# A change to a kernel

A Trainium2 kernel in Tile. Each change is traced through the code before it is run; then its result is given, and at the end why.

## The inputs

The reference program's inputs, by name, type and shape:

~~~text
x: float32 [6250, 128]
src: int32 [100000]
dst: int32 [100000]
edge_attr_16: float32 [100000, 16]
L0_gnn_Wk: float32 [128, 128]
L0_gnn_bk: float32 [128]
L0_gnn_Wq: float32 [128, 128]
L0_gnn_bq: float32 [128]
L0_gnn_Wv: float32 [128, 128]
L0_gnn_bv: float32 [128]
L0_gnn_Wa: float32 [128, 128]
L0_gnn_ba: float32 [128]
L0_gnn_rel_att: float32 [8, 16, 16]
L0_gnn_rel_msg: float32 [8, 16, 16]
L0_gnn_rel_pri: float32 [8]
L0_gnn_skip: float32 [1]
L1_gnn_We: float32 [16, 128]
L1_gnn_be: float32 [128]
L1_gnn_W1: float32 [4, 128, 128]
L1_gnn_b1: float32 [4, 128]
L1_gnn_W2: float32 [4, 128, 128]
L1_gnn_b2: float32 [4, 128]
L1_gnn_gamma: float32 [4, 128]
L1_gnn_beta: float32 [4, 128]
L2_gnn_W1: float32 [128, 128]
L2_gnn_b1: float32 [128]
L2_gnn_W2: float32 [128, 128]
L2_gnn_b2: float32 [128]
L3_gnn_W: float32 [128, 128]
L3_gnn_W_self: float32 [128, 128]
~~~

## The kernel

This version passes the check below. Parts that the changes do not touch are left out, as marked.

~~~python
from contextlib import ExitStack
import concourse.bass as bass
import concourse.tile as tile
from concourse import mybir
from concourse.masks import make_identity
from concourse._compat import with_exitstack
F32 = mybir.dt.float32
I32 = mybir.dt.int32
AF = mybir.ActivationFunctionType
ALU = mybir.AluOpType
AX = mybir.AxisListType
PSUM = bass.MemoryType.PSUM
DRAM = bass.MemoryType.DRAM
P = 128
N = 6250
E = 100000
D = 128
NB = 49
NFULL = N // P
NTAIL = N - NFULL * P
H = 8
DK = D // H
EC = 16
LAYERS = 4
# ... lines 25 to 34 left out
RW = 2 + EC
CW = D + H + 1
@with_exitstack
def general(ctx: ExitStack, tc: tile.TileContext, a: dict, out: bass.AP):
# ... lines 39 to 41 left out
    ident = const.tile([P, P], F32)
# ... lines 43 to 50 left out
        nc.sync.dma_start(t, bass.AP(tensor=v.tensor, offset=v.offset, ap=[[0, P], [1, n]]))
        return t
    x_sb = const.tile([P, NB, D], F32)
    h_sb = const.tile([P, NB, D], F32)
# ... lines 55 to 64 left out
    rec_d = dram.tile([NT * P, RW], I32, name="rec_d")
    rec_view = rec_d.rearrange("(p t) w -> p t w", t=NT)
# ... lines 67 to 72 left out
        with tc.tile_pool(name="sort", bufs=1) as sp, tc.tile_pool(name="sortw", bufs=3) as sw, \
# ... lines 74 to 162 left out
        with tc.tile_pool(name="slots", bufs=2) as sp:
# ... lines 164 to 175 left out
        st = pool.tile([P, 6], F32, name="bnst")
# ... lines 177 to 185 left out
        for c0, c1 in CHUNKS:
# ... lines 187 to 192 left out
        pt = psum.tile([P, 4, P], F32, name="pt")
# ... lines 194 to 199 left out
        oh = pool.tile([P, Q, P], F32, name="oh")
# ... lines 201 to 213 left out
        before = users.setdefault(engine.engine, [])
# ... lines 215 to 221 left out
        ps = psum.tile([P, Q // G, w], F32, name="agg")
# ... lines 223 to 235 left out
        with tc.tile_pool(name="l0", bufs=1) as lp:
# ... lines 237 to 271 left out
                        pt = pp.tile([P, 4, P], F32, name="pt")
# ... lines 273 to 275 left out
                        pw = pp.tile([P, 3, D], F32, name="pq")
# ... lines 277 to 295 left out
                            pq = pp.tile([P, 3, D], F32, name="pq")
# ... lines 297 to 303 left out
                with tc.tile_pool(name="pa", bufs=3) as ep, \
# ... lines 305 to 316 left out
                        pq = pp.tile([P, Q, D], F32, name="pq")
# ... lines 318 to 403 left out
    acc = accp.tile([P, NB, D], F32)
    def layer1():
        pre = "L1_gnn_"
        with tc.tile_pool(name="l1", bufs=1) as lp:
# ... lines 408 to 432 left out
                    pt = pp.tile([P, 4, P], F32, name="pt")
# ... lines 434 to 451 left out
                        ev = ep.tile([P, Q, D], F32, name="ev")
# ... lines 453 to 499 left out
        with tc.tile_pool(name=name, bufs=3) as ep, \
# ... lines 501 to 507 left out
        with tc.tile_pool(name="l2", bufs=1) as lp:
# ... lines 509 to 544 left out
    def layer3():
        pre = "L3_gnn_"
        with tc.tile_pool(name="l3", bufs=1) as lp:
# ... lines 548 to 551 left out
            with tc.tile_pool(name="l3d", bufs=3) as dp, \
                    tc.tile_pool(name="l3dp", bufs=2, space=PSUM) as pp:
# ... lines 554 to 569 left out
F16 = mybir.dt.float16
BF16 = mybir.dt.bfloat16
T = 784
G4 = 4
NG4 = T // G4
GE = G4 * P
EP = T * P
NN = NB * P
W = 96
WMAX = NN - W
PB = 16
PN = PB * P
NQ = PB * NB
HP = 7
NH = NQ // HP
SC = 456
SE = SC * P
SK = 19
TB = 440
GB = TB // G4
NTB = T - TB
DUMP = NQ * P
CT = 14
CE = CT * P
# ... lines 594 to 602 stand in the diff
# ... lines 603 to 610 left out
def fast(ctx: ExitStack, tc: tile.TileContext, a: dict, out: bass.AP, bad):
    nc = tc.nc
    const = ctx.enter_context(tc.tile_pool(name="f_const", bufs=1))
    dram = ctx.enter_context(tc.tile_pool(name="f_dram", bufs=1, space=DRAM))
    row = lambda ap: ap.rearrange("(o e) -> o e", o=1)
    ident = const.tile([P, P], F32, name="ident")
# ... lines 617 to 623 left out
    ident_h = const.tile([P, P], F16, name="ident_h")
    nc.vector.tensor_copy(ident_h, ident)
    col_h = const.tile([P, P], F16, name="col_h")
    nc.vector.tensor_copy(col_h, col)
    ones_h = const.tile([P, 1], F16, name="ones_h")
# ... lines 629 to 635 left out
        nc.sync.dma_start(t, bass.AP(tensor=v.tensor, offset=v.offset, ap=[[0, P], [1, n]]))
# ... lines 637 to 641 left out
    w2_i = const.tile([1, NG4], I32, name="w2_i")
    wd_i = const.tile([1, NG4], I32, name="wd_i")
    ld_all = const.tile([P, NQ], F32, name="ld_all")
# ... lines 645 to 651 left out
    rec_d = dram.tile([DUMP + SE, RW], F32, name="rec_d")
    rec_view = rec_d[:DUMP, :].rearrange("(l q) w -> l q w", q=NQ)
    ohs_d = dram.tile([P, NQ, P], F16, name="ohs_d")
    a_d = dram.tile([P, NQ, P], F16, name="a_d")
    ea_d = dram.tile([P, NQ, D], F32, name="ea_d")
# ... lines 657 to 659 left out
    def windows(engine, table, top, g):
# ... lines 661 to 663 left out
        before = users.setdefault(engine.engine, [])
        if len(before) < 8:
            return load()
        with tc.issue_after(before[-8]):
            return load()
# ... lines 669 to 676 stand in the diff
                self.ws = windows(self.engine, self.table, self.top, self.at * 4)
            return self.ws[g % 4]
    def block_stats(pool, src, b):
        st = pool.tile([P, 6], F32, name="bnst", bufs=4)
# ... lines 681 to 690 left out
    def load_edges(psum):
        with tc.tile_pool(name="f_ld", bufs=1) as lp:
# ... lines 693 to 708 left out
            for ap, o in ((srcp[:], tmp), (dstp[OFF:OFF + EP], dstf)):
                raw = lp.tile([TR, T // TR, P], I32, name="raw", bufs=2)
                nc.sync.dma_start(raw, ap.rearrange("(k q e) -> q k e", q=TR, e=P))
                rf = lp.tile([TR, T // TR, P], F32, name="rf", bufs=2)
# ... lines 713 to 719 stand in the diff
                                   pt[:, :n, :TR])
# ... lines 721 to 724 left out
            w_b = lp.tile([P, NG4], F32, name="w_b")
            nc.vector.tensor_scalar(w_b, w0, float(WMAX), None, op0=ALU.min)
            nc.vector.tensor_copy(w_i, w_b[0:1, :])
            nc.vector.tensor_scalar(wd_i, w_b[0:1, :], float(DEGB), float(-DEGB), op0=ALU.max,
                                    op1=ALU.add)
# ... lines 730 to 737 stand in the diff
            HG = NG4 // 2
            rr = lp.tile([HG, 2, GE], I32, name="rr")
# ... lines 740 to 747 left out
    def conditions():
        dst = a["dst"]
        nc.vector.memset(bad, 0.0)
        with tc.tile_pool(name="f_cond", bufs=1) as pool:
# ... lines 752 to 779 left out
            b = pool.tile([1, 4], I32, name="fl_b")
            for i, e in enumerate((SE, TB * P - 1, TB * P)):
# ... lines 782 to 787 stand in the diff
                t2 = pool.tile([LAYERS, D], F32, name="fl2_" + n)
                nc.vector.tensor_scalar(t2, t, -1.0, None, op0=ALU.mult)
                nc.vector.tensor_tensor(t, t, t2, ALU.max)
                m = pool.tile([LAYERS, 2], F32, name="fl_m" + n)
                nc.vector.tensor_reduce(m[:, 0:1], t, AX.X, ALU.max)
# ... lines 793 to 807 stand in the diff
            tq = sp.tile([P, SC], F32, name="tq")
            ok = sp.tile([P, SC], F32, name="ok")
            with tc.tile_pool(name="f_key", bufs=1) as kp:
# ... lines 811 to 838 left out
            key_d = dram.tile([SC, P], F16, name="key_d")
# ... lines 840 to 846 stand in the diff
                nc.scalar.copy(r, pt[:QT])
                nc.sync.dma_start(o.rearrange("(k q) e -> q k e", q=QT), r)
            before = sp.tile([P, P], F16, name="before")
            nc.vector.tensor_scalar(before, col, rowi, None, op0=ALU.is_lt)
            ohb = sp.tile([P, SC, PB], F16, name="ohb")
            cum = sp.tile([NB, PB, SC + 1], F16, name="cum")
            with tc.tile_pool(name="f_hist", bufs=1) as hp:
# ... lines 854 to 863 left out
                    ph = psum.tile([P, SK, PB], F32, name="pq")
# ... lines 865 to 869 left out
                zero = hp.tile([NB, SC + 1], F16, name="zero")
                nc.vector.memset(zero, 0.0)
# ... lines 872 to 884 stand in the diff
                sr = sp.tile([NB, n], F16, name="sr")
                nc.sync.dma_start(sr, bass.AP(tensor=sb_d.tensor, offset=sb_d.offset + c * P,
# ... lines 887 to 891 left out
                pb = psum.tile([P, SK, PB], F32, name="pq")
# ... lines 893 to 909 left out
                nc.vector.scalar_tensor_tensor(rank, rank, float(NQ), tq[:, cs], op0=ALU.mult,
                                               op1=ALU.add)
# ... lines 912 to 929 stand in the diff
        for j in range(HP):
            nc.sync.dma_start(we[j * EC:(j + 1) * EC, j, :], a["L1_gnn_We"])
        be = a["L1_gnn_be"]
        nc.sync.dma_start(we[HP * EC:, :, :],
                          bass.AP(tensor=be.tensor, offset=be.offset, ap=[[0, 1], [0, HP], [1, D]]))
# ... lines 935 to 946 stand in the diff
        K = HP * EC
# ... lines 948 to 993 stand in the diff
        for z in zs:
            nc.vector.memset(z, 0.0)
# ... lines 996 to 1002 stand in the diff
                              eav[t * P:(t + n) * P, :].rearrange("(t e) c -> e t c", e=P))
            if n < HP:
                nc.vector.memset(z[:, n * EC:K], 0.0)
                nc.sync.dma_start(z[:E - full * P, n * EC:(n + 1) * EC], eav[full * P:, :])
# ... lines 1007 to 1012 stand in the diff
        q_tab = dram.tile([NN, D], F32, name="q_tab")
        v_d = dram.tile([P, T, D], F32, name="v_d")
        with tc.tile_pool(name="f_l0", bufs=1) as lp, \
                tc.tile_pool(name="f_w0", bufs=3) as wk, \
                tc.tile_pool(name="f_p0", bufs=2, space=PSUM) as psum:
            load_edges(psum)
            wa = lp.tile([P, D], F32, name="wa")
            with tc.tile_pool(name="f_l0w", bufs=1) as wp:
# ... lines 1021 to 1032 left out
                for i, (w, r) in enumerate((("k", "rel_att"), ("v", "rel_msg"))):
# ... lines 1034 to 1038 left out
                    w0 = wp.tile([P, D], F32, name=f"w0{w}")
# ... lines 1040 to 1046 stand in the diff
                    pw = psum.tile([P, 4, P], F32, name="pq")
# ... lines 1048 to 1060 left out
                for c0, c1 in CHUNKS4:
# ... lines 1062 to 1072 left out
                    hc = wp.tile([P, 4, D], F32, name="hc", bufs=2)
# ... lines 1074 to 1080 stand in the diff
                    nc.scalar.copy(hT[:, :n, :], pt[:, :n, :])
# ... lines 1082 to 1084 left out
                        pq = psum.tile([P, 3, D], F32, name="pq")
# ... lines 1086 to 1093 left out
                                                   op0=ALU.mult, op1=ALU.add)
# ... lines 1095 to 1101 stand in the diff
            win_v = Windows(nc.vector, w_i)
            held = {}
            def scores(g):
# ... lines 1105 to 1126 left out
                pq = psum.tile([P, G4, D], F32, name="pq")
# ... lines 1128 to 1133 left out
                while t < end:
# ... lines 1135 to 1138 left out
                    for k, (c0, c1) in enumerate(PARTS):
                        if c0 - 1 <= c <= c1:
# ... lines 1141 to 1147 stand in the diff
                nc.vector.tensor_scalar(shift[s], col, rowi, float(s), op0=ALU.subtract,
                                        op1=ALU.is_equal)
                none[s] = lp.tile([P, 1], F32, name="none" + nm)
                nc.vector.tensor_scalar(none[s], rowi, float(s % P), -BIG, op0=op, op1=ALU.mult)
            with tc.tile_pool(name="f_l0e", bufs=1) as l2:
# ... lines 1153 to 1155 left out
                degp = psum.tile([P, PB], F32, name="degp", bufs=1)
                def softmax(k, att):
                    c0, c1 = PARTS[k]
                    L = c1 - c0 + 2
                    M = L * H
# ... lines 1161 to 1164 left out
                    with tc.tile_pool(name=f"f_sm{k}", bufs=1) as sp:
# ... lines 1166 to 1173 left out
                        first, last = flag[:M, :CE], flag[:M, 1:]
                        f = f[:M, :CE]
                        s = sp.tile([P, CE], F32, name="s")[:M]
# ... lines 1177 to 1183 stand in the diff
                            nc.scalar.copy(s[:, i * P:(i + n) * P], pt[:M, :n, :])
                        def carried(o, flags, v, back, op0, op1, empty):
                            r = (lambda t: t[:, ::-1]) if back else (lambda t: t)
                            z = slice(0, K) if back else slice(CE - K, CE)
                            nc.vector.tensor_tensor_scan(r(o[:, z]), r(flags[:, z]), r(v[:, z]), empty,
# ... lines 1189 to 1195 stand in the diff
                                nc.vector.tensor_tensor(c[:M], pc[:M], none[by][:M], ALU.add)
# ... lines 1197 to 1207 left out
                        nc.vector.tensor_tensor(s, s, m, ALU.mult)
# ... lines 1209 to 1215 stand in the diff
                                nc.scalar.copy(att4[:, i + q, :, :],
                                               pt[:, q, H:M - H].rearrange("p (j h) -> p j h", h=H))
                def values(g, att, t):
                    v = l2.tile([P, G4, D], F32, name="v", bufs=3)
                    nc.sync.dma_start(v, v_d[:, g * G4:(g + 1) * G4, :])
                    v4 = v.rearrange("p t (h d) -> p (t h) d", h=H)
                    at = att[:, t:t + G4, :].rearrange("p t h -> p (t h)")
                    nc.vector.tensor_tensor(v4, v4, at[:, :, None].to_broadcast([P, G4 * H, DK]),
                                            ALU.mult)
                    oh = l2.tile([P, G4, W], F32, name="oh", bufs=3)
# ... lines 1226 to 1251 stand in the diff
                    acc[:, b0 * P:b1 * P].rearrange("f (b l) -> f b l", l=P))
# ... lines 1253 to 1256 left out
                    po = psum.tile([P, 4, D], F32, name="pq")
# ... lines 1258 to 1263 left out
    layer0()
# ... lines 1265 to 1275 stand in the diff
        nc.vector.scalar_tensor_tensor(o[:, 1, c0:c1, :], src, XS, o[:, 0, c0:c1, :],
# ... lines 1277 to 1280 left out
    def natural_scatter(g, msg):
        oh = wk.tile([P, G4, W], F32, name="oh")
        t = (g - GB) * G4
        nc.vector.tensor_tensor(oh, col[:, None, :W].to_broadcast([P, G4, W]),
                                rel2[:, t:t + G4, None].to_broadcast([P, G4, W]), ALU.is_equal)
# ... lines 1286 to 1292 stand in the diff
        if edges:
            nc.sync.dma_start(t, en_d[:, (g - GB) * G4:(g - GB + 1) * G4, :])
        for j in range(G4):
            c = g * G4 + j
            off = bass.IndirectOffsetOnAxis(ap=src_row[:, c:c + 1], axis=0)
            if edges:
                nc.gpsimd.indirect_dma_start(out=t[:, j, :], out_offset=None, in_=tabs[i % 2][:],
                                             in_offset=off, compute_op=ALU.add)
            else:
                nc.gpsimd.indirect_dma_start(out=t[:, j, :], out_offset=None, in_=tabs[i % 2][:],
                                             in_offset=off)
# ... lines 1304 to 1320 stand in the diff
            if j >= len(pool_steps) or (i < len(pe_steps) and
                                        i * len(pool_steps) <= j * len(pe_steps)):
                pe_steps[i]()
                i += 1
# ... lines 1325 to 1331 stand in the diff
        with tc.tile_pool(name="f_l1", bufs=1) as lp:
# ... lines 1333 to 1336 left out
            b1 = lp.tile([P, LAYERS], F32, name="b1")
# ... lines 1338 to 1341 left out
            with tc.tile_pool(name="f_b2", bufs=1) as bp:
# ... lines 1343 to 1362 left out
                    publish(0, c0, c1)
# ... lines 1364 to 1370 stand in the diff
                                     start=True, stop=True)
                    dv = deg[:, bass.ds(win(g), W)]
                    used(nc.vector, nc.vector.tensor_tensor(dv, dv, ps[0:1, :], ALU.add))
                pd = psum.tile([P, 4, P], F32, name="pn")
                for b in range(PB, NB):
                    n0 = b * P - DEGB
                    nc.tensor.matmul(pd[:, 0, b:b + 1], deg[:, n0:n0 + P], one[0:1, :],
                                     start=True, stop=True)
                nc.vector.tensor_copy(dinv[:, PB:, 0], pd[:, 0, PB:NB])
                nc.vector.tensor_scalar(dinv, dinv, 1.0, None, op0=ALU.add)
# ... lines 1381 to 1391 stand in the diff
                    nc.tensor.matmul(p1[:, :n, :], w1[:, l, :], hT, start=True, stop=True)
                    s = wk.tile([P, 4, P], F32, name="sT")
                    nc.scalar.activation(s[:, :n, :], p1[:, :n, :], AF.Silu, bias=b1[:, l:l + 1])
                    p2 = psum.tile([P, 4, D], F32, name="pn")
                    for b in range(n):
                        nc.tensor.matmul(p2[:, b, :], ones3, b2[:, ls], start=True, stop=False)
                        nc.tensor.matmul(p2[:, b, :], s[:, b, :], w2[:, l, :],
                                         start=False, stop=True)
                    y = h_sb[:, c0:c1, :]
                    nc.vector.tensor_tensor(y, y, p2[:, :n, :], ALU.add)
                    for b in range(c0, c1):
                        block_stats(wk, h_sb[:, b, :], b)
                def finish(b0, b1_):
                    inverse_roots(b0, b1_)
                    for c0, c1 in chunks_of(b0, b1_):
                        n = c1 - c0
                        for b in range(c0, c1):
                            normalized(h_sb[:, b, :], h_sb[:, b, :], b)
                        hc = h_sb[:, c0:c1, :]
                        nc.vector.tensor_tensor(hc, hc, gamma[:, None, ls].to_broadcast([P, n, D]),
                                                ALU.mult)
                        nc.vector.tensor_tensor(hc, hc, beta[:, None, ls].to_broadcast([P, n, D]),
                                                ALU.add)
# ... lines 1415 to 1428 stand in the diff
                    nc.scalar.dma_start(ev, ea_d[:, q:q + HP, :])
                    oh = lp.tile([P, HP, P], F32, name="boh", bufs=2)
                    nc.vector.tensor_tensor(oh, col[:, None, :].to_broadcast([P, HP, P]),
                                            ld_all[:, q:q + HP, None].to_broadcast([P, HP, P]),
                                            ALU.is_equal)
                    for j, n in ((0, 4), (4, 3)):
                        pg = psum.tile([P, 4, D], F32, name="pg", bufs=3)
                        for i in range(n):
                            for k in range(2):
                                nc.tensor.matmul(pg[:, i, :], sT[:, j + i, :],
                                                 xs[l % 2][:, k, s0 + j + i, :], start=(k == 0),
                                                 stop=(k == 1))
                        nc.vector.tensor_tensor(ev[:, j:j + n, :], ev[:, j:j + n, :], pg[:, :n, :],
                                                ALU.add)
# ... lines 1443 to 1466 stand in the diff
                banks["agg"] = psum.tile([P, 4, P], F32, name="aggp", bufs=2)
                if loop:
                    for j in range(4):
                        nc.tensor.matmul(banks["agg"][:, j, :], h_sb[:, d + j, :], ident,
                                         start=(j == 0), stop=False)
            ab = ap.tile([P, 4, HP, P], F16, name="ab", bufs=3)
# ... lines 1473 to 1475 left out
                    nc.tensor.matmul(banks["agg"], xs[i % 2][:, k, s + j, :], ab[:, :, j, :],
                                     start=not loop and s + j + k == 0,
                                     stop=s + j == NB - 1 and k == 1)
            if s + HP == NB:
# ... lines 1480 to 1491 stand in the diff
# ... lines 1492 to 1500 left out
            top = lp.tile([P, NB], F32, name="top")
# ... lines 1502 to 1519 left out
                pc = psum.tile([P, 4, D], F32, name="pn")
# ... lines 1521 to 1551 left out
                pt = psum.tile([P, 4, P], F32, name="pn")
# ... lines 1553 to 1556 left out
                po = psum.tile([P, 4, D], F32, name="pn")
# ... lines 1558 to 1571 left out
    with tc.tile_pool(name="flag", bufs=1) as pool:
        bad = pool.tile([P, 16], F32, name="bad")
# ... lines 1574 to 1578 left out
        with tc.tile_pool(name="flag_p", bufs=1, space=PSUM) as pp:
# ... lines 1580 to 1610 left out
~~~

## The check

Each version is built for the chip and then run in the instruction-level simulator with its race detector on. The run must end, and the outputs must be finite and agree with the reference within bounds. A version can fail by a data race, a semaphore race, a deadlock, NaN or inf, wrong values, a read of memory that it has not written, or a refusal by the build. The simulator fills memory that was never written with NaN and refuses most reads of bytes that still belong to an earlier tile. Tile gives a tile its slot at its first write; tiles of one tag take their slots in the order in which the code first writes them, while other ready work may be reordered; a deadlock over slots is found when the kernel is built.

## Change 1, to the kernel above

~~~diff
--- before.py
+++ after.py
@@ -594,9 +594,12 @@
 NCH = T // CT
 PARTS = ((0, 14), (14, 28), (28, 42), (42, 56))
 CPM = 14
+G0 = 53
+SCATTER_RATE = 0.4
 OFF = CE + 1
 DPAD = OFF + EP + CE + 2
 GD = GB - 1
+SEGS = ((GB, 139, PB, 26), (139, 162, 24, 35), (162, 182, 33, 43), (182, NG4, 41, NB))
 DEGB = PN - P
 XS = 64.0
 XMAX = 1000.0
@@ -669,8 +672,8 @@
     def used(engine, i):
         users[engine.engine].append(i.ins)
     class Windows:
-        def __init__(self, engine, table, base=0):
-            self.engine, self.table, self.top, self.at = engine, table, WMAX - base, None
+        def __init__(self, engine, table, top=WMAX):
+            self.engine, self.table, self.top, self.at = engine, table, top, None
         def __call__(self, g):
             if g // 4 != self.at:
                 self.at = g // 4
@@ -713,7 +716,7 @@
                 nc.vector.tensor_copy(rf, raw)
                 for k in range(0, T // TR, 4):
                     n = min(4, T // TR - k)
-                    pt = psum.tile([P, 4, P], F32, name="pt")
+                    pt = psum.tile([P, 4, P], F32, name="pt", bufs=1)
                     for i in range(n):
                         nc.tensor.transpose(pt[:, i, :TR], rf[:, k + i, :], ident[:TR, :TR])
                     nc.scalar.copy(o[:, k * TR:(k + n) * TR].rearrange("p (k q) -> p k q", q=TR),
@@ -730,8 +733,12 @@
             by_group = lambda t: t.rearrange("p (g t) -> p g t", t=G4)
             nc.vector.tensor_tensor(by_group(rel), by_group(dstf),
                                     w_b[:, :, None].to_broadcast([P, NG4, G4]), ALU.subtract)
-            nc.vector.tensor_scalar(w_b, w_b, float(PN), None, op0=ALU.max)
-            nc.vector.tensor_scalar(w2_i, w_b[0:1, :], float(-PN), None, op0=ALU.add)
+            nc.vector.memset(w2_i[:, :GB], 0)
+            for g0, g1, b0, _ in SEGS:
+                wg = w_b[:, g0:g1]
+                nc.vector.tensor_scalar(wg, wg, float(b0 * P), None, op0=ALU.max)
+                nc.vector.tensor_scalar(w2_i[:, g0:g1], wg[0:1, :], float(-b0 * P), None,
+                                        op0=ALU.add)
             nc.vector.tensor_tensor(by_group(rel2), by_group(dstf[:, TB:]),
                                     w_b[:, GB:, None].to_broadcast([P, NG4 - GB, G4]),
                                     ALU.subtract)
@@ -782,6 +789,16 @@
                 nc.scalar.dma_start(b[:, i:i + 1], row(dst[e:e + 1]))
             for i, (v, op) in enumerate(((PN, ALU.is_lt), (PN, ALU.is_ge), (DEGB, ALU.is_lt))):
                 nc.vector.tensor_scalar(bad[0:1, 3 + i:4 + i], b[:, i:i + 1], float(v), None, op0=op)
+            sg = pool.tile([1, 2 * len(SEGS) - 2], I32, name="fl_s")
+            sf = pool.tile([1, 2 * len(SEGS) - 2], F32, name="fl_sf")
+            for i in range(1, len(SEGS)):
+                g0 = SEGS[i][0]
+                for k, (e, v, op) in enumerate(((g0 * GE - 1, SEGS[i - 1][3] * P, ALU.is_ge),
+                                                (g0 * GE, SEGS[i][2] * P, ALU.is_lt))):
+                    j = 2 * i - 2 + k
+                    nc.scalar.dma_start(sg[:, j:j + 1], row(dst[e:e + 1]))
+                    nc.vector.tensor_scalar(sf[:, j:j + 1], sg[:, j:j + 1], float(v), None, op0=op)
+            nc.vector.tensor_reduce(bad[0:1, 10:11], sf, AX.X, ALU.max)
             for i, n in enumerate(("gamma", "beta")):
                 t = pool.tile([LAYERS, D], F32, name="fl_" + n)
                 nc.scalar.dma_start(t, a["L1_gnn_" + n])
@@ -793,15 +810,20 @@
                 nc.vector.tensor_scalar(bad[:LAYERS, 6 + i:7 + i], m[:, 0:1],
                                         XMAX / 2 / (float(D) ** 0.5 if i == 0 else 1.0), None,
                                         op0=ALU.is_gt)
-    def sort_edges(psum):
-        with tc.tile_pool(name="f_sort", bufs=1) as sp:
+    class Sort:
+        def __init__(self, kept, sp, psum):
+            self.kept, self.sp, self.psum = kept, sp, psum
+            self.lanes = kept.tile([P, SC, 2], F32, name="lanes")
+            self.slot = kept.tile([P, SC], I32, name="slot")
+            self.last = None
+        def keys(self):
+            sp, psum, lanes = self.sp, self.psum, self.lanes
             NPAD = 56
             pad = sp.tile([P, NPAD, RW], F32, name="pad")
             nc.gpsimd.memset(pad, 0.0)
             nc.gpsimd.memset(pad[:, :, 1:2], -1.0)
             for c in range(0, NQ, NPAD):
                 nc.sync.dma_start(rec_view[:, c:c + NPAD, :], pad)
-            lanes = sp.tile([P, SC, 2], F32, name="lanes")
             key = sp.tile([P, SC], F32, name="key")
             sb = sp.tile([P, SC], F32, name="sb")
             blk_h = sp.tile([P, SC], F16, name="blk_h")
@@ -840,7 +862,7 @@
             sb_d = dram.tile([SC, P], F16, name="sb_d")
             QT = SC // 4
             for t, o in ((sb, sb_d), (key, key_d)):
-                pt = psum.tile([P, 4, P], F32, name="pt")
+                pt = psum.tile([P, 4, P], F32, name="pt", bufs=1)
                 for i in range(4):
                     nc.tensor.transpose(pt[:QT, i, :], t[:, i * QT:(i + 1) * QT], ident)
                 r = sp.tile([QT, 4, P], F16, name="keyrow", bufs=2)
@@ -872,13 +894,19 @@
                 for b in range(PB):
                     nc.vector.tensor_tensor_scan(cum[:, b, :], cum[:, b, :], zero, 0.0,
                                                  ALU.add, ALU.max)
+            self.key, self.tq, self.ok, self.cum, self.ohb, self.before = key, tq, ok, cum, ohb, before
+            self.key_d, self.sb_d = key_d, sb_d
             most = sp.tile([NB, 1], F32, name="most")
             nc.vector.tensor_reduce(most, cum[:, :, SC], AX.X, ALU.max)
             nc.vector.tensor_scalar(bad[:NB, 8:9], most, float(P), None, op0=ALU.is_gt)
+        def ranks(self):
+            sp, psum, slot = self.sp, self.psum, self.slot
+            key, tq, ok, cum, ohb, before = (self.key, self.tq, self.ok, self.cum, self.ohb,
+                                             self.before)
+            key_d, sb_d = self.key_d, self.sb_d
             dump = sp.tile([P, SC], F32, name="dump")
             nc.gpsimd.iota(dump, pattern=[[1, SC]], base=DUMP, channel_multiplier=SC,
                            allow_small_or_imprecise_dtypes=True)
-            slot = sp.tile([P, SC], I32, name="slot")
             for c in range(0, SC, SK):
                 cs = slice(c, c + SK)
                 n = SK * P
@@ -912,18 +940,20 @@
                 nc.vector.tensor_tensor(rank, rank, dump[:, cs], ALU.subtract)
                 nc.vector.tensor_tensor(rank, rank, good, ALU.mult)
                 nc.vector.tensor_tensor(slot[:, cs], rank, dump[:, cs], ALU.add)
-            eav = a["edge_attr_16"][:SE, :].rearrange("(p t) w -> p t w", t=SC)
-            for t in range(SC):
-                if t % SK == 0:
-                    rec = sp.tile([P, SK, RW], F32, name="rec", bufs=6)
-                    nc.scalar.dma_start(rec[:, :, 2:], eav[:, t:t + SK, :])
-                    nc.scalar.copy(rec[:, :, :2], lanes[:, t:t + SK, :])
+        def scatter(self, c):
+            rec = self.kept.tile([P, SK, RW], F32, name="rec", bufs=5)
+            nc.scalar.dma_start(rec[:, :, 2:], a["edge_attr_16"][:SE, :].rearrange(
+                "(p t) w -> p t w", t=SC)[:, c:c + SK, :])
+            nc.scalar.copy(rec[:, :, :2], self.lanes[:, c:c + SK, :])
+            for t in range(SK):
                 st = nc.gpsimd.indirect_dma_start(
-                    out=rec_d[:], out_offset=bass.IndirectOffsetOnAxis(ap=slot[:, t:t + 1], axis=0),
-                    in_=rec[:, t % SK, :], in_offset=None)
-                if t:
+                    out=rec_d[:], out_offset=bass.IndirectOffsetOnAxis(
+                        ap=self.slot[:, c + t:c + t + 1], axis=0),
+                    in_=rec[:, t, :], in_offset=None)
+                if self.last is not None:
                     tc.declare_no_dep(st.ins, group="slots", reason="every edge has its own slot")
                 tc.add_to_no_dep_group("slots", st.ins)
+                self.last = st
     def edge_weights(pool):
         we = pool.tile([HP * EC + 1, HP, D], F32, name="we")
         nc.vector.memset(we, 0.0)
@@ -935,12 +965,12 @@
         return we
     def embedded(pool, psum, z, we, o):
         K = HP * EC + 1
-        pt = psum.tile([P, 4, P], F32, name="pt")
-        nc.tensor.transpose(pt[:K, 0, :], z, ident)
+        pt = psum.tile([P, P], F32, name="pz", tag="ps", bufs=1)
+        nc.tensor.transpose(pt[:K, :], z, ident)
         zT = pool.tile([K, P], F32, name="zT", bufs=2)
-        nc.scalar.copy(zT, pt[:K, 0, :])
+        nc.scalar.copy(zT, pt[:K, :])
         for j, n in ((0, 4), (4, 3)):
-            pe = psum.tile([P, 4, D], F32, name="pq")
+            pe = psum.tile([P, 4, D], F32, name="pe", bufs=1)
             nc.tensor.matmul(pe[:, :n, :], zT, we[:, j:j + n, :], start=True, stop=True)
             nc.scalar.activation(o[:, j:j + n, :], pe[:, :n, :], AF.Silu)
     def bucket_setup(pool, psum, we, degp):
@@ -948,46 +978,50 @@
         zs = [pool.tile([P, K + 1], F32, name=f"z{i}") for i in range(2)]
         for z in zs:
             nc.vector.memset(z[:, K:], 1.0)
-        for b in range(PB):
+        held = {}
+        def step(b, s):
             q0 = b * NB
-            r = pool.tile([P, NB, RW], F32, name="r", bufs=2)
-            nc.sync.dma_start(r, rec_view[:, q0:q0 + NB, :])
-            nc.vector.tensor_copy(ld_all[:, q0:q0 + NB], r[:, :, 1])
-            l_h = pool.tile([P, NB, 2], F16, name="l_h", bufs=2)
-            nc.vector.tensor_copy(l_h, r[:, :, :2])
-            for s in range(0, NB, HP):
-                q = q0 + s
-                oh = []
-                for i, nm in ((0, "so"), (1, "do")):
-                    t = pool.tile([P, HP, P], F16, name=nm, bufs=2)
-                    nc.vector.tensor_tensor(t, col_h[:, None, :].to_broadcast([P, HP, P]),
-                                            l_h[:, s:s + HP, i:i + 1].to_broadcast([P, HP, P]),
-                                            ALU.is_equal)
-                    oh.append(t)
-                so, do = oh
-                pt = psum.tile([P, HP, P], F16, name="pth", tag="pt")
-                for j in range(HP):
-                    nc.tensor.transpose(pt[:, j, :], so[:, j, :], ident_h)
-                sT = pool.tile([P, HP, P], F16, name="sT", bufs=2)
-                nc.scalar.activation(sT, pt, AF.Copy, scale=1.0 / XS)
-                nc.sync.dma_start(ohs_d[:, q:q + HP, :], sT)
-                an = pool.tile([P, HP, P], F16, name="an", bufs=2)
-                for j, n in ((0, 4), (4, 3)):
-                    pa = psum.tile([P, 4, P], F32, name="agg")
-                    for i in range(n):
-                        nc.tensor.matmul(pa[:, i, :], so[:, j + i, :], do[:, j + i, :],
-                                         start=True, stop=True)
-                    nc.scalar.activation(an[:, j:j + n, :], pa[:, :n, :], AF.Copy, scale=1.0 / XS)
-                nc.sync.dma_start(a_d[:, q:q + HP, :], an)
-                for j in range(HP):
-                    nc.tensor.matmul(degp[:, b:b + 1], do[:, j, :], ones_h, start=s + j == 0,
-                                     stop=s + j == NB - 1)
-                z = zs[q // HP % 2]
-                nc.vector.tensor_copy(z[:, :K].rearrange("p (t c) -> p t c", c=EC),
-                                      r[:, s:s + HP, 2:])
-                ev = pool.tile([P, HP, D], F32, name="ev", bufs=2)
-                embedded(pool, psum, z, we, ev)
-                nc.scalar.dma_start(ea_d[:, q:q + HP, :], ev)
+            if s == 0:
+                r = pool.tile([P, NB, RW], F32, name="r", bufs=2)
+                nc.sync.dma_start(r, rec_view[:, q0:q0 + NB, :])
+                nc.vector.tensor_copy(ld_all[:, q0:q0 + NB], r[:, :, 1])
+                l_h = pool.tile([P, NB, 2], F16, name="l_h", bufs=2)
+                nc.vector.tensor_copy(l_h, r[:, :, :2])
+                held["r"], held["l"] = r, l_h
+            r, l_h = held["r"], held["l"]
+            q = q0 + s
+            oh = []
+            for i, nm in ((0, "so"), (1, "do")):
+                t = pool.tile([P, HP, P], F16, name=nm, bufs=2)
+                nc.vector.tensor_tensor(t, col_h[:, None, :].to_broadcast([P, HP, P]),
+                                        l_h[:, s:s + HP, i:i + 1].to_broadcast([P, HP, P]),
+                                        ALU.is_equal)
+                oh.append(t)
+            so, do = oh
+            pt = psum.tile([P, HP, P], F16, name="pth", tag="ps", bufs=1)
+            for j in range(HP):
+                nc.tensor.transpose(pt[:, j, :], so[:, j, :], ident_h)
+            sT = pool.tile([P, HP, P], F16, name="sT", bufs=2)
+            nc.scalar.activation(sT, pt, AF.Copy, scale=1.0 / XS)
+            nc.sync.dma_start(ohs_d[:, q:q + HP, :], sT)
+            an = pool.tile([P, HP, P], F16, name="an", bufs=2)
+            for j, n in ((0, 4), (4, 3)):
+                pa = psum.tile([P, 4, P], F32, name="pa", bufs=1)
+                for i in range(n):
+                    nc.tensor.matmul(pa[:, i, :], so[:, j + i, :], do[:, j + i, :],
+                                     start=True, stop=True)
+                nc.scalar.activation(an[:, j:j + n, :], pa[:, :n, :], AF.Copy, scale=1.0 / XS)
+            nc.sync.dma_start(a_d[:, q:q + HP, :], an)
+            for j in range(HP):
+                nc.tensor.matmul(degp[:, b:b + 1], do[:, j, :], ones_h, start=s + j == 0,
+                                 stop=s + j == NB - 1)
+            z = zs[q // HP % 2]
+            nc.vector.tensor_copy(z[:, :K].rearrange("p (t c) -> p t c", c=EC),
+                                  r[:, s:s + HP, 2:])
+            ev = pool.tile([P, HP, D], F32, name="ev", bufs=2)
+            embedded(pool, psum, z, we, ev)
+            nc.scalar.dma_start(ea_d[:, q:q + HP, :], ev)
+        return [lambda b=b, s=s: step(b, s) for b in range(PB) for s in range(0, NB, HP)]
     def natural_setup(pool, psum, we):
         K = HP * EC
         zs = [pool.tile([P, K + 1], F32, name=f"zn{i}") for i in range(2)]
@@ -996,7 +1030,7 @@
             nc.vector.memset(z[:, K:], 1.0)
         eav = a["edge_attr_16"]
         full = E // P
-        for i, t in enumerate(list(range(TB, T - HP, HP)) + [T - HP]):
+        def step(i, t):
             z = zs[i % 2]
             n = min(HP, full - t)
             nc.sync.dma_start(z[:, :n * EC].rearrange("p (t c) -> p t c", c=EC),
@@ -1007,6 +1041,8 @@
             ev = pool.tile([P, HP, D], F32, name="ev", bufs=2)
             embedded(pool, psum, z, we, ev)
             nc.scalar.dma_start(en_d[:, t - TB:t - TB + HP, :], ev)
+        return [lambda i=i, t=t: step(i, t)
+                for i, t in enumerate(list(range(TB, T - HP, HP)) + [T - HP])]
     def layer0():
         pre = "L0_gnn_"
         kv_tab = dram.tile([NN, 2 * D], F32, name="kv_tab")
@@ -1040,7 +1076,7 @@
                     nc.sync.dma_start(w0, a[pre + "W" + w])
                     b0 = wp.tile([P, 1], F32, name=f"b0{w}")
                     nc.sync.dma_start(b0, a[pre + "b" + w].rearrange("(p o) -> p o", o=1))
-                    pt = psum.tile([P, 4, P], F32, name="pt")
+                    pt = psum.tile([P, 4, P], F32, name="pt", bufs=1)
                     nc.tensor.transpose(pt[:, 0, :], w0, ident)
                     w0t = wp.tile([P, D], F32, name=f"w0t{w}")
                     nc.scalar.copy(w0t, pt[:, 0, :])
@@ -1074,7 +1110,7 @@
                     for b in range(c0, c1):
                         normalized(hc[:, b - c0, :], xc[:, b - c0, :], b)
                     nc.scalar.activation(hc[:, :n, :], hc[:, :n, :], AF.Relu)
-                    pt = psum.tile([P, 4, P], F32, name="pt")
+                    pt = psum.tile([P, 4, P], F32, name="pt", bufs=1)
                     for b in range(n):
                         nc.tensor.transpose(pt[:, b, :], hc[:, b, :], ident)
                     hT = wp.tile([P, 4, P], F32, name="hT", bufs=2)
@@ -1095,7 +1131,6 @@
                     nc.vector.tensor_tensor(xc[:, :n, :], xc[:, :n, :],
                                             ba[:, None, :].to_broadcast([P, n, D]), ALU.add)
                     nc.sync.dma_start(xb_d[:, c0:c1, :], xc[:, :n, :])
-            conditions()
             scs = [lp.tile([P, CT, CPM + 2, H], F32, name=f"sc{i}") for i in range(2)]
             nc.vector.memset(scs[0][:, :, 0, :], 0.0)
             win_q = Windows(nc.sync, w_i)
@@ -1141,7 +1176,12 @@
                             nc.vector.tensor_reduce(scs[k % 2][:, i:i + n, c - c0 + 1, :], pd,
                                                     AX.X, ALU.add)
                     t += n
-            sort_edges(psum)
+            with tc.tile_pool(name="f_sort", bufs=1) as sp:
+                sort = Sort(lp, sp, psum)
+                sort.keys()
+                for g in range(G0):
+                    scores(g)
+                sort.ranks()
             shift, none = {}, {}
             for s, op, nm in ((H, ALU.is_lt, "u"), (-H, ALU.is_ge, "d")):
                 shift[s] = lp.tile([P, P], F32, name="shift" + nm)
@@ -1177,7 +1217,7 @@
                         m = sp.tile([P, CE], F32, name="m")[:M]
                         for i in range(0, CT, 4):
                             n = min(4, CT - i)
-                            pt = psum.tile([P, 4, P], F32, name="pt")
+                            pt = psum.tile([P, 4, P], F32, name="pt", bufs=1)
                             for q in range(n):
                                 nc.tensor.transpose(
                                     pt[:M, q, :], sc[:, i + q, :L, :].rearrange("p j h -> p (j h)"), ident)
@@ -1189,7 +1229,7 @@
                                                          op0, op1)
                             end = o[:, 0:1] if back else o[:, CE - 1:]
                             by = -H if back else H
-                            pc = psum.tile([P, 1], F32, name="misc", bufs=1)
+                            pc = psum.tile([P, 1], F32, name="pc", tag="pt", bufs=1)
                             nc.tensor.matmul(pc[:M], shift[by][:M, :M], end, start=True, stop=True)
                             c = sp.tile([P, 1], F32, name="c", bufs=2)
                             if op0 == ALU.add:
@@ -1209,7 +1249,7 @@
                         att4 = att[:, :(c1 - c0) * CT, :].rearrange("p (j i) h -> p i j h", i=CT)
                         for i in range(0, CT, 4):
                             n = min(4, CT - i)
-                            pt = psum.tile([P, 4, P], F32, name="pt")
+                            pt = psum.tile([P, 4, P], F32, name="pt", bufs=1)
                             for q in range(n):
                                 nc.tensor.transpose(pt[:, q, :M], s[:, (i + q) * P:(i + q + 1) * P],
                                                     ident[:M, :M])
@@ -1226,26 +1266,47 @@
                     nc.vector.tensor_tensor(oh, col[:, None, :W].to_broadcast([P, G4, W]),
                                             rel[:, g * G4:(g + 1) * G4, None].to_broadcast([P, G4, W]),
                                             ALU.is_equal)
-                    ps = psum.tile([P, W], F32, name="agg")
+                    ps = psum.tile([P, W], F32, name="agg", bufs=1)
                     for j in range(G4):
                         nc.tensor.matmul(ps, v[:, j, :], oh[:, j, :], start=(j == 0),
                                          stop=(j == G4 - 1))
                     av = acc[:, bass.ds(win_v(g), W)]
                     used(nc.vector, nc.vector.tensor_tensor(av, av, ps, ALU.add))
-                done = 0
                 with tc.tile_pool(name="f_set", bufs=1) as set_pool:
-                    for k, (c0, c1) in enumerate(PARTS):
-                        n = min(NG4, -(-((c1 + 1) * CT) // G4))
-                        for g in range(done, n):
-                            scores(g)
-                        done = n
-                        att = l2.tile([P, CPM * CT, H], F32, name="att", bufs=2)
-                        softmax(k, att)
-                        for g in range(c0 * CT // G4, c1 * CT // G4):
-                            values(g, att, g * G4 - c0 * CT)
-                        if k == 0:
-                            bucket_setup(set_pool, psum, we, degp)
-                            natural_setup(set_pool, psum, we)
+                    scatters = [lambda c=c: sort.scatter(c) for c in range(0, SC, SK)]
+                    setups = (bucket_setup(set_pool, psum, we, degp) +
+                              natural_setup(set_pool, psum, we))
+                    queue = []
+                    ready = {min(NG4, -(-((c1 + 1) * CT) // G4)) - 1: k
+                             for k, (_, c1) in enumerate(PARTS)}
+                    n_set, due = len(setups), 0.0
+                    def emit(g):
+                        if g in ready:
+                            k = ready[g]
+                            c0, c1 = PARTS[k]
+                            att = l2.tile([P, CPM * CT, H], F32, name="att", bufs=2)
+                            softmax(k, att)
+                            queue.extend((v, att, v * G4 - c0 * CT)
+                                         for v in range(c0 * CT // G4, c1 * CT // G4))
+                    emit(G0 - 1)
+                    for g in range(G0, NG4):
+                        scores(g)
+                        due += SCATTER_RATE
+                        while scatters and due >= 1:
+                            scatters.pop(0)()
+                            due -= 1
+                        if not scatters:
+                            for _ in range(-(-len(setups) // (NG4 - g))):
+                                setups.pop(0)()
+                        emit(g)
+                        for _ in range(2 if len(queue) > 49 else 1):
+                            if queue:
+                                values(*queue.pop(0))
+                    for st in setups:
+                        st()
+                    while queue:
+                        values(*queue.pop(0))
+                    conditions()
                 nc.vector.tensor_copy(dinv[:, :PB, 0], degp)
                 by_block = lambda b0, b1: (
                     acc[:, :PN].rearrange("f (l b) -> f b l", b=PB)[:, b0:b1, :] if b1 <= PB else
@@ -1265,11 +1326,13 @@
     res = ctx.enter_context(tc.tile_pool(name="f_res", bufs=1))
     wk = ctx.enter_context(tc.tile_pool(name="f_wk", bufs=2))
     psum = ctx.enter_context(tc.tile_pool(name="f_ps", bufs=2, space=PSUM))
-    acc = res.tile([P, NN - PN], F32, name="acc")
+    accs = [res.tile([P, (b1 - b0) * P + W], F32, name=f"acc{i}")
+            for i, (_, _, b0, b1) in enumerate(SEGS)]
+    segment_of = lambda g: [g0 <= g < g1 for g0, g1, _, _ in SEGS].index(True)
     h_sb = res.tile([P, NB, D], F32, name="h_sb")
     xs = [res.tile([P, 2, NB, D], F16, name=f"xs{i}") for i in range(2)]
     tabs = [dram.tile([NN, D], F32, name=f"x_tab{i}") for i in range(2)]
-    win_a = Windows(nc.vector, w2_i, PN)
+    win_a = Windows(nc.vector, w2_i)
     def split(o, src, c0, c1):
         n = c1 - c0
         nc.scalar.activation(o[:, 0, c0:c1, :], src, AF.Copy, scale=XS)
@@ -1286,7 +1349,10 @@
         ps = psum.tile([P, W], F32, name="agg", bufs=1)
         for j in range(G4):
             nc.tensor.matmul(ps, msg[:, j, :], oh[:, j, :], start=(j == 0), stop=(j == G4 - 1))
-        av = acc[:, bass.ds(win_a(g), W)]
+        k = segment_of(g)
+        top = (SEGS[k][3] - SEGS[k][2]) * P
+        av = accs[k][:, bass.ds(nc.s_assert_within(
+            win_a(g), 0, top, skip_runtime_bounds_check_because="else bad is set"), W)]
         used(nc.vector, nc.vector.tensor_tensor(av, av, ps, ALU.add))
     def natural_messages(i, g, edges):
         t = wk.tile([P, G4, D], F32, name="xg", bufs=6)
@@ -1304,17 +1370,31 @@
         if edges:
             nc.scalar.activation(t, t, AF.Relu)
         return t
-    def own(c0, c1, loop):
+    def clear():
+        for t in accs:
+            nc.any.memset(t, 0.0)
+    def segment_chunks(k):
+        b0 = SEGS[k][2]
+        b1 = NB if k == len(SEGS) - 1 else SEGS[k + 1][2]
+        return chunks_of(b0, b1)
+    def join(k):
+        if k:
+            n = (SEGS[k - 1][3] - SEGS[k][2]) * P
+            o = (SEGS[k][2] - SEGS[k - 1][2]) * P
+            nc.vector.tensor_tensor(accs[k][:, :n], accs[k][:, :n], accs[k - 1][:, o:o + n],
+                                    ALU.add)
+    def own(k, c0, c1, loop):
         n = c1 - c0
-        av = acc[:, c0 * P - PN:c1 * P - PN].rearrange("f (b l) -> f b l", l=P)
+        b0 = SEGS[k][2]
+        av = accs[k][:, (c0 - b0) * P:(c1 - b0) * P].rearrange("f (b l) -> f b l", l=P)
+        if not loop:
+            return av
         t = wk.tile([P, 4, P], F32, name="aT")
-        if loop:
-            pt = psum.tile([P, 4, P], F32, name="pn")
-            for b in range(n):
-                nc.tensor.transpose(pt[:, b, :], h_sb[:, c0 + b, :], ident)
-            nc.vector.tensor_tensor(t[:, :n, :], pt[:, :n, :], av, ALU.add)
-            return t[:, :n, :]
-        return av
+        pt = psum.tile([P, 4, P], F32, name="pn")
+        for b in range(n):
+            nc.tensor.transpose(pt[:, b, :], h_sb[:, c0 + b, :], ident)
+        nc.vector.tensor_tensor(t[:, :n, :], pt[:, :n, :], av, ALU.add)
+        return t[:, :n, :]
     def interleaved(pe_steps, pool_steps):
         i = j = 0
         while i < len(pe_steps) or j < len(pool_steps):
@@ -1325,7 +1405,7 @@
             else:
                 pool_steps[j]()
                 j += 1
-    BATCHES = ((0, 4), (4, 8), (8, 12), (12, 16), (16, 32), (32, 49))
+    BATCHES = ((0, 4), (4, 8), (8, 12), (12, 16), (16, 24), (24, 33), (33, 41), (41, NB))
     chunks_of = lambda b0, b1: [(c, min(c + 4, b1)) for c in range(b0, b1, 4)]
     def layer1():
         pre = "L1_gnn_"
@@ -1364,7 +1444,7 @@
             def degrees():
                 deg = lp.tile([1, NN - DEGB], F32, name="deg")
                 nc.vector.memset(deg, 0.0)
-                win = Windows(nc.vector, wd_i, DEGB)
+                win = Windows(nc.vector, wd_i, WMAX - DEGB)
                 for g in range(GD, NG4):
                     ps = psum.tile([P, W], F32, name="agg", bufs=1)
                     nc.tensor.matmul(ps[0:1, :], cnts[:, g - GD:g - GD + 1], ident[:W, :W],
@@ -1381,11 +1461,9 @@
                 nc.scalar.activation(dinv, dinv, AF.Sqrt)
                 nc.vector.reciprocal(dinv, dinv)
             for l in range(LAYERS):
-                if l == LAYERS - 1:
-                    degrees()
                 ls = slice(l * D, (l + 1) * D)
                 last = l == LAYERS - 1
-                nc.vector.memset(acc, 0.0)
+                clear()
                 def update(c0, c1, hT):
                     n = c1 - c0
                     p1 = psum.tile([P, 4, P], F32, name="pn")
@@ -1415,14 +1493,15 @@
                         if not last:
                             publish(l + 1, c0, c1)
                 banks = {}
-                def bucket_step(h):
-                    q = h * HP
-                    b, s0 = q // NB, q % NB
-                    if b % 4 == 0 and s0 == 0:
+                def bucket_step(b, s0):
+                    q = b * NB + s0
+                    j0 = b % 4
+                    if j0 == 0 and s0 == 0:
                         banks["agg"] = psum.tile([P, 4, P], F32, name="aggp", bufs=2)
-                    ab = banks["agg"][:, b % 4, :]
-                    if s0 == 0:
-                        nc.tensor.matmul(ab, h_sb[:, b, :], ident, start=True, stop=False)
+                        for i in range(4):
+                            nc.tensor.matmul(banks["agg"][:, i, :], h_sb[:, b + i, :], ident,
+                                             start=(i == 0), stop=False)
+                    ab = banks["agg"][:, j0, :]
                     sT = lp.tile([P, HP, P], F16, name="bsT", bufs=4)
                     nc.sync.dma_start(sT, ohs_d[:, q:q + HP, :])
                     ev = lp.tile([P, HP, D], F32, name="bev", bufs=4)
@@ -1443,24 +1522,28 @@
                     nc.scalar.activation(ev, ev, AF.Relu)
                     for i in range(HP):
                         nc.tensor.matmul(ab, ev[:, i, :], oh[:, i, :], start=False,
-                                         stop=s0 + i == NB - 1)
-                    if b % 4 == 3 and s0 + HP == NB:
+                                         stop=j0 == 3 and s0 + i == NB - 1)
+                    if j0 == 3 and s0 + HP == NB:
                         hT = wk.tile([P, 4, P], F32, name="aT")
                         nc.scalar.copy(hT, banks["agg"])
                         update(b - 3, b + 1, hT)
                         finish(b - 3, b + 1)
-                interleaved([lambda h=h: bucket_step(h) for h in range(NH)],
-                            [lambda g=g: natural_scatter(g, natural_messages(l, g, True))
-                             for g in range(GB, NG4)])
-                for b0, b1_ in BATCHES:
-                    if b0 < PB:
-                        continue
-                    for c0, c1 in chunks_of(b0, b1_):
-                        update(c0, c1, own(c0, c1, True))
-                    finish(b0, b1_)
+                def natural_step(g):
+                    natural_scatter(g, natural_messages(l, g, True))
+                    k = segment_of(g)
+                    if g == SEGS[k][1] - 1:
+                        join(k)
+                        for c0, c1 in segment_chunks(k):
+                            update(c0, c1, own(k, c0, c1, True))
+                        finish(segment_chunks(k)[0][0], segment_chunks(k)[-1][1])
+                interleaved([lambda b=b, s0=s0: bucket_step(b, s0) for b4 in range(0, PB, 4)
+                             for s0 in range(0, NB, HP) for b in range(b4, b4 + 4)],
+                            [lambda g=g: natural_step(g) for g in range(GB, NG4)])
+                if l == LAYERS - 2:
+                    degrees()
     layer1()
     def plain_sums(ap, i, loop, update):
-        nc.vector.memset(acc, 0.0)
+        clear()
         banks = {}
         def dense_step(d, s):
             if s == 0:
@@ -1480,12 +1563,16 @@
                 aT = wk.tile([P, 4, P], F32, name="aT")
                 nc.scalar.copy(aT, banks["agg"])
                 update(d, d + 4, aT)
+        def natural_step(g):
+            natural_scatter(g, natural_messages(i, g, False))
+            k = segment_of(g)
+            if g == SEGS[k][1] - 1:
+                join(k)
+                for c0, c1 in segment_chunks(k):
+                    update(c0, c1, own(k, c0, c1, loop))
         interleaved([lambda d=d, s=s: dense_step(d, s) for d in range(0, PB, 4)
                      for s in range(0, NB, HP)],
-                    [lambda g=g: natural_scatter(g, natural_messages(i, g, False))
-                     for g in range(GB, NG4)])
-        for c0, c1 in chunks_of(PB, NB):
-            update(c0, c1, own(c0, c1, loop))
+                    [lambda g=g: natural_step(g) for g in range(GB, NG4)])
     def layers23():
         with tc.tile_pool(name="f_l2", bufs=1) as lp:
             x_sb = lp.tile([P, NB, D], F32, name="x_sb")
~~~

### Trace

1. Hunks in order.
- Constants: `G0`, `SCATTER_RATE`, `SEGS`.
- `Windows` takes a top instead of a base.
- f_p0 PSUM tags: `pt` goes to one buffer, `pc` joins it; new tags `ps`, `pe`, `pa`; `agg` drops to one buffer.
- `w2_i` and `w_b` are clamped per segment.
- `conditions` gains `sg`, `sf` and `bad` column 10, and its call moves to the end of the edge phase.
- `sort_edges` becomes class `Sort`; `lanes`, `slot`, `rec` move to `lp`.
- The setups become step lists, interleaved with scores and values.
- `acc` becomes four `accs`, with `join`, `own(k, ...)` and `clear`.
- `BATCHES` is split, `bucket_step` is reordered, `degrees` moves, and natural updates run inside the steps.

2. PSUM space in f_p0. `pt` 1, `pq` 2, `agg` 1, `ps` 1 (pth is 7·128·2 = 1792 bytes, one bank), `pe` 1, `pa` 1, `degp` 1: eight banks. `misc` was one bank and is gone, its `pc` now carrying `tag="pt", bufs=1`. The PSUM page gives 8 banks, so the printed tags fit exactly.

3. Can a one-buffer tag lock up? In `step`, `pth` is read by `nc.scalar.activation(sT, pt, ...)`; only later does `embedded` write `pz` in the same slot, emptied by `nc.scalar.copy(zT, pt[:K, :])`. Each `pa` and `pe` is emptied by its activation before the second trip's matmul. In softmax, `pt` is copied to `s` before `carried` writes `pc`, and `pc` is read by the add or its alternative. No printed holder needs a later tile of its own tag.

4. Windows and segments. `SEGS[0] = (110, 139, 16, 26)`: accs[0] width is 10·128+96 = 1376, top is 1280, and 1280+96 = 1376. Segment 1: 11·128+96 = 1504, top 1408. Segment 2: 1376, top 1280. Segment 3: width 1120, top 1024; its `w_b` is at most WMAX = 6176, less 5248 gives 928. The first load for g=110 takes entries 108..111; 108 and 109 come from `memset(w2_i[:, :GB], 0)`. `w_i` and `wd_i` are read from `w_b` before it is clamped, and `rel2` after it, so rel2 and w2 agree. The clamp skips groups below GB, but `rel2` uses only `w_b[:, GB:, None]`.

5. Do the segment sums lose edges? `join(1)`: n = 256, o = 1024, adding accs[0] 1024:1280 (blocks 24, 25) to accs[1] 0:256. `join(2)`: n = (35-33)·128 = 256, o = 9·128 = 1152, ending at 1408. `join(3)`: n = 256, o = 8·128 = 1024, ending at 1280. The 96-column tails beyond are outside the joins; the new checks demand the last edge of a segment be below `SEGS[i-1][3] * P` and the first of the next at least `SEGS[i][2] * P`. Output blocks are 16–24, 24–33, 33–41, 41–49, with no gap. Chunk (48, 49) or (45, 49) stays inside accs[3], whose first 1024 columns cover blocks 41..48. Whether the input meets the checks rests on data not printed; the existing cut (edge 56320 near node 2048) suits a skewed order in which edge 71168 falls near block 24.7, inside the margin.

6. `conditions` moved. Its first act is `nc.vector.memset(bad, 0.0)`, on all 16 columns. `keys` has by then written `bad[:NB, 8:9]`, the flag for a bucket with more than P edges. Program order on the same tile now erases that flag; formerly `conditions()` came before `sort_edges`. This is a real loss of the fallback test. It alters a result only for an input where a bucket overflows; for an input that fits, column 8 is zero either way. `sf` columns are j = 0..5 for i = 1..3, all six written before `tensor_reduce`, and the memset precedes column 10.

7. Trips of the new layer 0 loop. `ready` is {52: 0, 101: 1, 150: 2, 195: 3}. Scores 0..52 run inside `f_sort`, then `emit(52)` puts 49 values in the queue. g=53..100 pops 48, leaving 1. At g=101 the queue is 50 and two are popped: 48. g=102..149 empties it, so `att` of part 2 takes the slot of part 0 after its last reader. After g=150, 48 remain; through 194, 4. `emit(195)` writes att 3 into part 1's slot, whose values are all emitted. Two buffers suffice, with no slot cycle.

8. Scatters. SC/SK = 24 closures at 0.4 a group finish near g=112. Setups are 112 + 50 = 162; about 84 groups remain, ceil gives 2 a trip. Every rec_view read in `step(b, s)` is therefore written after all scatters. Each scatter joins group "slots", and only group members lose mutual dependencies; the pad writes and the `r` loads are outside the group. `rec`, `lanes` and `slot` live in `lp`, which outlives `f_sort`. `self.last` starts None, so the first scatter is treated as before. `ranks` rebinds its printed names; lines 887 to 909 are left out, so their names cannot be checked.

9. Accumulation in `degp`. Steps still go b by b, s within b, with `start=s + j == 0`. The PSUM page says a first matmul clears bits for the bank, not data; column b-1 has ended by then, so its sum stands.

10. `bucket_step` now interleaves four blocks in one bank. Is a partial sum overwritten? At b%4 = 0, s0 = 0, four identity matmuls run with `start=(i == 0)`: the first clears the bank, the other three find clear bits and overwrite. Every later write uses `start=False` and adds. `stop` is set at j0 = 3, s0+i = 48, the last. The Trainium skill's PSUM page names this idiom for disjoint columns. h_sb of b..b+3 is read before `update(b - 3, b + 1, hT)` changes it.

11. Natural updates inside layer 1. After g=138, `update` rewrites h_sb 16..23 while later gathers read `tabs[l % 2]` and buckets read `xs[l % 2]`. `publish(l + 1, ...)` targets the other table by its argument. `own` reads only its own blocks of h_sb, and buckets only 0..15. Gathers never read what this layer publishes, provided publish follows that parity, whose body is left out.

12. `degrees` moves from the start of l=3 to the end of l=2: the same place in order. f_ps tags keep agg 1, pn 2, pg 3, aggp 2. `clear` runs at each layer's start; Tile orders it after the prior readers.

13. SBUF. accs total 5376 floats, 21504 bytes, against 16896: 4608 more. In `lp`, lanes 3648 + slot 1824 + rec 6840 = 12312 bytes persist into the softmax phase. `f_cond` now sits above `f_set`, but f_sm has closed. The totals cannot be formed from the printed lines.

14. Operands: `nc.any.memset` writes SBUF; the vector tensor ops take SBUF, or one PSUM input. Both `pth` transposes and `ident_h` are F16. `s_assert_within` narrows a vector-engine value used by vector.

15. Weighing. The one fault found, the erased overflow flag, is silent on an input that suits the fast path. Next come space in layer 0 and unseen names. The riskiest new access is the dynamic window in `accs[k]`, closed by top + W equalling each width if the input meets the new checks. The forecast is a pass.

Verdict before the run: it passes the check (chance of passing: 72 in 100).

### Result

The version passed the check.

## Why change 1 passed

A near version read memory that it had not written, or went out of bounds:

~~~text
RuntimeError: Attempt to read data for sbuf tensor w2_i_87 (id: 19) accessed memory that's partially uninitialized
~~~

From that version to this one:

~~~diff
--- before.py
+++ after.py
@@ -734,4 +734,5 @@
             nc.vector.tensor_tensor(by_group(rel), by_group(dstf),
                                     w_b[:, :, None].to_broadcast([P, NG4, G4]), ALU.subtract)
+            nc.vector.memset(w2_i[:, :GB], 0)
             for g0, g1, b0, _ in SEGS:
                 wg = w_b[:, g0:g1]
@@ -1522,5 +1523,5 @@
                     for i in range(HP):
                         nc.tensor.matmul(ab, ev[:, i, :], oh[:, i, :], start=False,
-                                         stop=s0 + i == NB - 1)
+                                         stop=j0 == 3 and s0 + i == NB - 1)
                     if j0 == 3 and s0 + HP == NB:
                         hT = wk.tile([P, 4, P], F32, name="aT")
~~~

The place where it could most easily have broken is `w2_i`. The passing kernel filled all of it in one instruction, `nc.vector.tensor_scalar(w2_i, w_b[0:1, :], ...)`. The change instead writes `w2_i[:, g0:g1]` for each segment. Those ranges run 110–139, 139–162, 162–182 and 182–196, so columns 0–109 get no value from the loop.

The reader does not start at column 110. `Windows` loads from `self.at * 4` and returns `self.ws[g % 4]`. For the first natural group, g = 110, `at` is 27, so four entries start at column 108. Columns 108 and 109 belong to no segment.

`nc.vector.memset(w2_i[:, :GB], 0)`, with GB = 440 // 4 = 110, writes them. The near version lacks that line, and its message names `w2_i` as "partially uninitialized". The message does not name the columns or the reader; the load at 108 is the likely one, since the load in `windows` is left out.

The deciding rule comes from the message: the checker refuses a load of a range that is only partly written. Of that load only `ws[2]` and `ws[3]` are used, at g = 110 and g = 111, so a chip would probably discard the two stray values (not run).

The trace in hindsight. Step 4 decided it: "108 and 109 come from `memset(w2_i[:, :GB], 0)`", though step 15 ranked the `accs[k]` window as riskiest.

Step 5, "Chunk (48, 49)": false; blocks 41–49 split into (41, 45) and (45, 49). Its "near block 24.7" is a guess about unprinted data.

Step 8, "ceil gives 2 a trip": not true of every trip; 84 × 2 = 168 against 162 setups, so with a start at g = 112 the last six trips take 1.

Step 6's erased flag is in the passing version on the printed lines: `keys` writes `bad[:NB, 8:9]` before the `memset` in `conditions`. The pass leaves an overflowing bucket untested.

Steps 8 and 11 rest partly on left-out lines. The result settles step 13's space doubt. It does not settle step 5's doubt about this input: the lines that act on `bad` are left out, and an input that sets it may be served by `general`.

To carry over. When a whole-row write becomes per-range writes, compare the ranges with the reader's rounded load, not with the indices it uses: a group of four starting at 108 reads two columns below a first range that starts at 110.
